# A change to a kernel

A Trainium2 kernel in Tile for eight cores. Each change is traced through the code before it is run; then its result is given, and at the end why.

## The inputs

From the reference program:

~~~python
kernel_name = 'mk_prb_d1_jaxref_r4_2d4126'
~~~

The reference program's inputs, by name, type and shape, before any split over the cores:

~~~text
L0_attn_x: bfloat16 [8, 512, 256]
L0_attn_W_q: bfloat16 [256, 256]
L0_attn_b_q: bfloat16 [256]
L0_attn_W_k: bfloat16 [256, 256]
L0_attn_b_k: bfloat16 [256]
L0_attn_W_v: bfloat16 [256, 256]
L0_attn_b_v: bfloat16 [256]
L0_attn_W_o: bfloat16 [256, 256]
L0_attn_b_o: bfloat16 [256]
L0_attn_rel_k_table: bfloat16 [5, 16]
L0_attn_rel_v_table: bfloat16 [5, 16]
L0_ffn_W_r: bfloat16 [256, 256]
L0_ffn_W_k: bfloat16 [256, 256]
L0_ffn_W_v: bfloat16 [256, 256]
L0_ffn_mu_r: bfloat16 [256]
L0_ffn_mu_k: bfloat16 [256]
~~~

## The kernel

This version passes the check below.

~~~python
import ml_dtypes
import numpy as np
import concourse.replica_groups as rg
from concourse import mybir
from concourse.libnrt import PhysicalAddress
ET = mybir.EngineType
AF = mybir.ActivationFunctionType
ALU = mybir.AluOpType
BF = mybir.dt.bfloat16
F32 = mybir.dt.float32
NCORES = 8
NJ = 4
ORDER = """
warm bn0 mab ag0 mask sq0 bn1 rc0 ag1 xn0 sq1 bcol tbl rc1 tr0 xn1 bn3 tr1 eT0 ag3 ebc eT1 K0 bn2 Q0 eK0 Q1
qA0 vb K1 V0 ag2 eQ1 qB0 rs2 eK1 SC0 qA1 SC1 rvd E0 eV0 misc xn2 wtv xn3 E1 M0 qB1 tr2 emisc qf0 SC2 R eT2 SC3
E2 M1 pdA0 AV0 Q2 pdA1 ewv E3 M2 SC4 eQ2 dgA E4 K2 ma0 qA2 SC5 eK2 wtr peA AV1 E5 V2 qB2 M4 wtk abr0 SC6 abr1
SC7 abk0 E6 abrs pdB0 rr00 eV2 E7 rr01 abk1 pem M5 SC8 mm0 rr10 th0 abks SC9 ma1 E8 rr11 pdB1 M7 md0 kk00 th1
nr0 SC10 nm0 E9 mm1 kk01 ma2 AV4 AV2 E10 ek0 M3 SC11 dgB ma3 E11 AV5 ek20 SC12 M6 AV3 md1 E12 kk10 nr1 M8 SC13
nm1 M9 kk11 peB E13 SC14 ek1 AV8 AV11 mm3 E14 AV10 ek21 SC15 E15 M13 kv0 mm2 SC16 eF0 ot0 E16 AV7 M12 AV6 pz0
AV9 ot1 SC17 M16 SC18 eO1 E17 eO0 md2 pj0 E18 nr2 kv1 M17 yo0 SC19 nm2 X0 pz1 eF1 E19 pj1 AV13 AV14 yo1 AV15
AV17 X1 AV12 md30 AV18 nr30 ot2 AV16 nm30 md31 eO2 AV19 ot30 pz2 nr31 pj2 eO30 pz3 nm31 pj30 yo2 ot31 eO31 X2
pj31 yo3 X3
"""
NC_ = 128 + 8 + 2 + 2
def input_shard_spec():
    return {"L0_attn_x": (("core_a", "core_b", "hbm"), None, None)}
def _consts():
    c = np.zeros((128, NC_), np.float32)
    p = np.arange(128)
    c[p, p] = 1.0
    c[p, 128 + p // 16] = 1.0
    c[:, 136] = (p // 16) % 2 == 0
    c[:, 137] = (p // 16) % 2 == 1
    c[0, 138:140] = -1.0
    c[1, 138] = 1.0
    c[2, 139] = 1.0
    return c.astype(ml_dtypes.bfloat16)
def _addr(arm, rank):
    base = arm.logical - arm.logical % NCORES
    return PhysicalAddress.from_phys(rg.logical_to_physical_core_id(base + rank, trn_type="TRN2"))
def kernel(tc, ins, outs):
    nc = tc.nc
    x, out = ins["L0_attn_x"], outs[0]
    W = {k: ins["L0_attn_W_" + k] for k in "qkvo"}
    B = {k: ins["L0_attn_b_" + k] for k in "qkvo"}
    FW = {k: ins["L0_ffn_W_" + k] for k in "rkv"}
    mu = {k: ins["L0_ffn_mu_" + k] for k in "rk"}
    rk, rv = ins["L0_attn_rel_k_table"], ins["L0_attn_rel_v_table"]
    cdram = nc.inline_tensor(_consts(), name="kconsts")
    V, S, G, T = nc.vector, nc.scalar, nc.gpsimd, nc.tensor
    with (
        tc.sbuf_pool(name="sb", bufs=1) as sb,
        tc.psum_pool(name="pss", bufs=2) as pss,
        tc.psum_pool(name="pso", bufs=1) as pso,
        tc.psum_pool(name="psm", bufs=3) as psm,
        tc.manual_schedule(),
    ):
        def tl(shape, name, dt=BF):
            return sb.tile(shape, dt, name=name)
        def pm(shape, name, dt=F32):
            return psm.tile(shape, dt, name=name, tag="m")
        every = [tl([128, NCORES, 256], f"every{j}") for j in range(NJ)]
        Y = [tl([128, 256], f"y{j}") for j in range(NJ)]
        X = tl([128, 4, 256], "X")
        cst = tl([128, NC_], "cst")
        rows = tl([1, 2, 256], "rows")
        bvb, bo0, rvb = tl([128, 256], "bvb"), tl([128, 256], "bo0"), tl([128, 48], "rvb")
        rkrep = tl([5, 8, 16], "rkrep")
        w = {k: tl([128, 2, 256], "w" + k) for k in "qkvo"}
        fw = {k: tl([128, 2, 256], "fw" + k) for k in "rkv"}
        ident, b8, D = cst[:, 0:128], cst[:, 128:136], cst[0:5, 138:140]
        xv = x[0].rearrange("(j p) c -> p j c", p=128)
        def ld(e, t, src):
            e.dma_start(out=t, in_=src)
        def wsrc(a):
            return a[:, :].rearrange("(a p) d -> p a d", p=128)
        def row(e, i, src):
            ld(e, rows[:, i], src[:].unsqueeze(0))
        ones = tl([128, 512], "ones")
        bqk = tl([128, 2, 2, 128], "bqk")
        V.memset(bqk[:], 0.0)
        G.memset(bo0[:], 0.0)
        S.preload_act_table_set("sqrt_and_others")
        ld(nc.sync, X[:, 0], xv[:, 0])
        ld(nc.scalar, cst[:], cdram[:, :])
        ld(nc.sync, X[:, 1], xv[:, 1])
        ld(nc.sync, w["k"][:], wsrc(W["k"]))
        ld(nc.sync, w["q"][:], wsrc(W["q"]))
        ld(nc.sync, X[:, 2:4], xv[:, 2:4])
        ld(G, bqk[0:1, 1].rearrange("p a b -> p (a b)"), B["k"][:].unsqueeze(0))
        ld(G, bqk[0:1, 0].rearrange("p a b -> p (a b)"), B["q"][:].unsqueeze(0))
        ld(G, bqk[1:2, 1].rearrange("p a (h d) -> p (a h) d", d=16), rk[0:1, :].unsqueeze(1).to_broadcast([1, 16, 16]))
        ld(nc.sync, w["v"][:], wsrc(W["v"]))
        ld(nc.sync, bvb[:], B["v"][:].unsqueeze(0).to_broadcast([128, 256]))
        ld(nc.sync, rvb[:], rv[0:3, :].rearrange("r d -> (r d)").unsqueeze(0).to_broadcast([128, 48]))
        ld(nc.sync, fw["r"][:], wsrc(FW["r"]))
        ld(nc.sync, fw["k"][:], wsrc(FW["k"]))
        row(nc.sync, 0, mu["r"])
        row(nc.sync, 1, mu["k"])
        ld(nc.sync, rkrep[:], rk[:, :].unsqueeze(1).to_broadcast([5, 8, 16]))
        ld(nc.sync, fw["v"][:], wsrc(FW["v"]))
        wov = W["o"][:, :].rearrange("(t g r) d -> t r g d", t=2, g=2)
        for t in range(2):
            ld(nc.sync, w["o"][64 * t : 64 * t + 64], wov[t])
        ld(nc.sync, bo0[0:1], B["o"][:].unsqueeze(0))
        with tc.collective(
            replica_groups=[list(range(NCORES))], shared_outs=[e[:] for e in every], sems=NJ
        ) as cc:
            xnT = tl([128, 2, 514], "xnT")
            KT = tl([128, 2, 514], "KT")
            QAB = tl([128, 2, 2, 512], "QAB")
            VV = tl([128, 4, 2, 16, 17], "VV")
            maskA = tl([128, 2, 256], "maskA")
            eps = tl([128, 1], "eps", F32)
            vb = tl([128, 16, 16], "vb")
            nhalf = tl([128, 2], "nhalf", F32)
            okm = tl([128, 2, 128], "okm", mybir.dt.uint16)
            rvd = tl([128, 2, 17], "rvd")
            OT = tl([128, 4, 2, 128], "OT")
            warm = tl([128, 512], "warm")
            V.memset(warm[:], 0.0)
            V.memset(ones[:], 1.0)
            V.memset(eps[:], 1e-5)
            G.memset(nhalf[:], -0.5)
            G.memset(xnT[:, :, 0:2], 0.0)
            G.memset(KT[:, :, 0:2], 0.0)
            G.memset(VV[:, :, 1, :, 16:17], 1.0)
            G.memset(VV[0:1, 0, 0], 0.0)
            G.memset(rvd[:, :, 16:17], 0.0)
            G.memset(okm[:], 1)
            G.memset(OT[:], 0.0)
            def warmup(n):
                ps = pss.tile([128, 2, 512], F32, name="pswarm", tag="s")
                for i in range(n):
                    T.matmul(ps[:, i % 2], lhsT=warm[:, 0:128], rhs=warm[:], start=True, stop=True, skip_group_check=True)
            st = tl([128, 4, 6], "st", F32)
            mv = tl([128, 4, 2], "mv", F32)
            ve = tl([128, 4], "ve", F32)
            rstd = tl([128, 4], "rstd", F32)
            nmr = tl([128, 4], "nmr", F32)
            xn = tl([128, 4, 256], "xn")
            def stats(j):
                V.bn_stats(st[:, j], X[:, j])
                V.bn_aggr(mv[:, j], st[:, j])
            def rs(j0, n):
                s = slice(j0, j0 + n)
                G.tensor_scalar(ve[:, s], mv[:, s, 1], 1e-5, None, ALU.add)
                G.tensor_tensor(rstd[:, s], ve[:, s], nhalf[:, 0:n], ALU.pow)
            def rs_act(j):
                S.activation(ve[:, j : j + 1], mv[:, j, 1:2], AF.Sqrt, bias=eps[:])
            def xnorm(j):
                V.tensor_scalar(xn[:, j], X[:, j], mv[:, j, 0:1], rstd[:, j : j + 1], ALU.subtract, ALU.mult)
            def xnorm_act(j):
                G.tensor_scalar(nmr[:, j : j + 1], mv[:, j, 0:1], rstd[:, j : j + 1], -1.0, ALU.mult, ALU.mult)
                S.activation(xn[:, j], X[:, j], AF.Identity, bias=nmr[:, j : j + 1], scale=rstd[:, j : j + 1])
            psT_ = {}
            def tr(j0, n):
                ps = psT_[j0] = pm([128, 2, n * 128], "psT", BF)
                for j in range(j0, j0 + n):
                    for c in range(2):
                        T.transpose(
                            ps[:, c, 128 * (j - j0) : 128 * (j - j0) + 128], xn[:, j, 128 * c : 128 * c + 128], ident
                        )
            def eT(j0, n):
                V.tensor_copy(xnT[:, :, 2 + 128 * j0 : 2 + 128 * (j0 + n)], psT_[j0][:])
            mAB = tl([128, 2], "mAB", F32)
            def qk_mm(nm, ps, j0, n):
                bi = "qk".index(nm)
                for t in range(2):
                    if j0 == 0:
                        T.matmul(ps[:, t], lhsT=bqk[:, bi, t], rhs=ones[:, 0 : 128 * n], start=True, stop=False)
                    for c in range(2):
                        T.matmul(
                            ps[:, t], lhsT=w[nm][:, c, 128 * t : 128 * t + 128],
                            rhs=xnT[:, c, 2 + 128 * j0 : 2 + 128 * (j0 + n)], start=(j0 > 0 and c == 0), stop=(c == 1),
                        )
            Qf = tl([128, 2, 512], "Qf")
            bcol = tl([128, 2, 2], "bcol", F32)
            def bcol_pe():
                ps = ps_["bcol"] = pm([128, 2, 2], "psbc")
                for i in range(2):
                    for t in range(2):
                        T.matmul(
                            ps[:, i, t : t + 1], lhsT=bqk[:, i, t], rhs=ones[:, 0:1], start=True, stop=True,
                            skip_group_check=True,
                        )
            def e_bcol():
                V.tensor_copy(bcol[:], ps_["bcol"][:])
            ps_ = {}
            def qk_pe(nm, j0, n):
                if nm == "k" and j0 == 0:
                    ps_["qk0"] = pss.tile([128, 2, 512], F32, name="psqk0", tag="s")
                if j0 == 0:
                    p = ps_["qk0"][:, "kq".index(nm), 0:256].rearrange("p (a b) -> p a b", a=2)
                else:
                    p = pm([128, 2, 128 * n], "ps" + nm)[:]
                ps_[nm, j0] = p
                qk_mm(nm, p, j0, n)
            def ev_k(j0, n):
                s = slice(2 + 128 * j0, 2 + 128 * (j0 + n))
                if j0 == 0:
                    V.tensor_copy(KT[:, :, s], ps_["k", j0])
                else:
                    for t in range(2):
                        V.tensor_scalar(KT[:, t, s], ps_["k", j0][:, t], bcol[:, 1, t : t + 1], None, ALU.add)
            def ev_q(j0, n):
                s = slice(128 * j0, 128 * (j0 + n))
                for t in range(2):
                    V.tensor_scalar(Qf[:, t, s], ps_["q", j0][:, t], bcol[:, 0, t : t + 1], None, ALU.add)
            def q_a(j0, n):
                s = slice(128 * j0, 128 * (j0 + n))
                V.tensor_tensor(QAB[:, 0, :, s], Qf[:, :, s], maskA[:, :, 0 : 128 * n], ALU.mult)
            def q_b(j0, n):
                s = slice(128 * j0, 128 * (j0 + n))
                V.tensor_tensor(QAB[:, 1, :, s], Qf[:, :, s], QAB[:, 0, :, s], ALU.subtract)
            U = [(0, 0, 0), (0, 0, 1)]
            U += [(1, 1, 0), (1, 1, 1), (0, 1, 0), (0, 1, 1)]
            U += [(k, 2, t) for k in (2, 1, 0) for t in range(2)]
            U += [(k, 3, t) for t in range(2) for k in (3, 2, 0, 1)]
            PT = {u: tl([128, 8, 128], f"PT{u[0]}{u[1]}{u[2]}") for u in U}
            pst_ = {}
            def score(u):
                k, j, gp = u
                ps = pss.tile([128, 2, 2, 256], F32, name="pssc", tag="s")
                for t in range(2):
                    for b in range(2):
                        r = 64 * gp + 32 * b
                        T.matmul(
                            ps[:, b, t],
                            lhsT=KT[r : r + 32, t, 2 + 128 * k : 130 + 128 * k],
                            rhs=QAB[r : r + 32, :, t, 128 * j : 128 * j + 128],
                            start=True, stop=True, skip_group_check=True,
                        )
                pst_[u] = ps
            def expu(u):
                k, j, gp = u
                S.activation(
                    PT[u][:].rearrange("p h q -> p (h q)"), pst_[u][:].rearrange("p b t x -> p (b t x)"), AF.Exp, scale=0.25
                )
            def maskp(u):
                k, j, gp = u
                if k == j:
                    G.affine_select(
                        PT[u][:], PT[u][:], [[0, 8], [1, 128]], ALU.is_ge, 0.0, base=-2, channel_multiplier=-1
                    )
                elif k == j - 1:
                    a = PT[u][96:128, :, 0:1]
                    G.affine_select(a, a, [[0, 8], [0, 1]], ALU.is_ge, 0.0, base=30, channel_multiplier=-1)
            po = {}
            def av(u):
                k, j, gp = u
                first = j not in po
                if first:
                    po[j] = pso.tile([128, 272], F32, name="po", tag="o")
                for t in range(2):
                    for b in range(2):
                        for e in range(2):
                            h = 8 * gp + 4 * t + 2 * b + e
                            T.matmul(
                                po[j][:, 17 * h : 17 * h + 17], lhsT=PT[u][:, 4 * b + 2 * t + e],
                                rhs=VV[:, k, 1, h], start=(first and t + b + e == 0), stop=False,
                                skip_group_check=True,
                            )
            def av_md(j, gp=None):
                hs = slice(0, 16) if gp is None else slice(8 * gp, 8 * gp + 8)
                for m in range(2):
                    T.matmul(
                        po[j][:, 17 * hs.start : 17 * hs.stop], lhsT=ident,
                        rhs=md[:, j, m, hs].rearrange("p h d -> p (h d)"),
                        start=False, stop=(m == 1), skip_group_check=True,
                    )
            def hperm(a):
                return a.rearrange("p (t g r) -> p g t r", t=2, g=2)
            def vproj(jp):
                ps = ps_["v", jp] = pm([128, 2, 256], "psv")
                for jj in range(2):
                    j = 2 * jp + jj
                    for c in range(2):
                        T.matmul(
                            ps[:, jj], lhsT=xnT[:, c, 2 + 128 * j : 130 + 128 * j], rhs=hperm(w["v"][:, c]),
                            start=(c == 0), stop=(c == 1),
                        )
            def eV(jp):
                ps = ps_["v", jp]
                V.tensor_tensor(
                    VV[:, 2 * jp : 2 * jp + 2, 1, :, 0:16], ps[:].rearrange("p j (h d) -> p j h d", d=16),
                    vb[:].unsqueeze(1).to_broadcast([128, 2, 16, 16]), ALU.add,
                )
                j0 = 2 * jp
                nc.sync.dma_start(out=VV[1:128, j0 : j0 + 2, 0], in_=VV[0:127, j0 : j0 + 2, 1])
                lo = max(j0, 1)
                nc.sync.dma_start(out=VV[0:1, lo : j0 + 2, 0], in_=VV[127:128, lo - 1 : j0 + 1, 1])
            rd = tl([128, 6], "rd", F32)
            R = tl([128, 2, 8], "R")
            def misc_b():
                ps = ps_["misc"] = pm([128, 8], "psmisc")
                T.matmul(ps[:, 0:2], lhsT=rkrep[:].rearrange("r h d -> r (h d)"), rhs=D, start=True, stop=True)
                for wi in range(2):
                    for c in range(2):
                        T.matmul(
                            ps[:, 2 + 2 * wi + c : 3 + 2 * wi + c], lhsT=rows[:, wi, 128 * c : 128 * c + 128],
                            rhs=ones[0:1, 0:1], start=True, stop=True,
                        )
            def e_misc():
                V.tensor_copy(rd[:], ps_["misc"][:, 0:6])
            def mk_R():
                for m in range(2):
                    V.tensor_scalar(R[:, m], b8, rd[:, m : m + 1], None, ALU.mult)
            pd = tl([128, 2, 2, 512], "pd")
            pe = tl([128, 4, 2, 16], "pe")
            md = tl([128, 4, 2, 16, 17], "md")
            def pdm(hf, m):
                s = slice(256 * hf, 256 * hf + 256)
                V.tensor_tensor(
                    pd[:, m, :, s], Qf[:, :, s], KT[:, :, 1 + m + 256 * hf : 257 + m + 256 * hf], ALU.mult
                )
            def diag_pe(hf):
                ps = pm([128, 2, 2, 16], "pst")
                for jj in range(2):
                    j = 2 * hf + jj
                    s = slice(128 * j, 128 * j + 128)
                    for m in range(2):
                        for t in range(2):
                            o = ps[:, jj, m].rearrange("p (g t r) -> p g t r", g=2, t=2)[:, :, t]
                            T.matmul(o, lhsT=pd[:, m, t, s], rhs=b8, start=True, stop=False, skip_group_check=True)
                            T.matmul(o, lhsT=Qf[:, t, s], rhs=R[:, m], start=False, stop=True, skip_group_check=True)
                ps_["pst", hf] = ps
            def pexp(hf):
                S.activation(pe[:, 2 * hf : 2 * hf + 2], ps_["pst", hf][:], AF.Exp, scale=0.25)
            def md_add(j):
                V.tensor_tensor(md[:, j], VV[:, j], rvd[:].unsqueeze(2).to_broadcast([128, 2, 16, 17]), ALU.add)
            def md_mul(j):
                G.tensor_tensor(md[:, j], md[:, j], pe[:, j].unsqueeze(3).to_broadcast([128, 2, 16, 17]), ALU.mult)
            rl = tl([128, 4, 16], "rl", F32)
            On = tl([128, 4, 16, 16], "On")
            def pov(j):
                return po[j][:].rearrange("p (h d) -> p h d", d=17)
            def nrec(j, hs):
                V.reciprocal(rl[:, j, hs], pov(j)[:, hs, 16])
            def nmul(j, hs):
                V.tensor_tensor(
                    On[:, j, hs], pov(j)[:, hs, 0:16],
                    rl[:, j, hs].unsqueeze(2).to_broadcast([128, hs.stop - hs.start, 16]), ALU.mult,
                )
            def ot(j, cs):
                ps = ps_["ot", j, cs[0]] = pm([128, len(cs), 128], "pot", BF)
                for i, c in enumerate(cs):
                    T.transpose(ps[:, i], On[:, j, 8 * c : 8 * c + 8, :].rearrange("p h d -> p (h d)"), ident)
            def eO(j, cs):
                n = len(cs)
                V.copy_predicated(OT[:, j, cs[0] : cs[0] + n], okm[:, 0:n], ps_["ot", j, cs[0]][:])
            py = {}
            def proj0(j):
                py[j] = pm([128, 256], "py")
                T.matmul(py[j][:], lhsT=ones[:, 0:128], rhs=bo0[:], start=True, stop=False)
                T.matmul(py[j][:], lhsT=ident, rhs=X[:, j], start=False, stop=False)
            def proj(j, cs):
                for c in cs:
                    T.matmul(py[j][:], lhsT=OT[:, j, c], rhs=w["o"][:, c], start=False, stop=(c == 1))
            def yout(j):
                V.tensor_tensor(Y[j][:], py[j][:], F[:, j], ALU.add)
            ov = out[:, :, :].rearrange("b (j p) c -> j p b c", p=128)
            def exchange(j):
                for arm in tc.SwitchCoreId(engines=[ET.Pool, ET.SP], n=128):
                    rank = arm.logical % NCORES
                    root = _addr(arm, 0)
                    if rank != 0:
                        mask = rg.get_dma_mask_from_physical(arm.pa.phys, root.phys)
                        cc.remote_dma(
                            every[j][:, rank, :], Y[j][:], remote_sem=cc.sems[j],
                            pid=root.pnc, routing_id=root.rid, dma_engine_mask=mask,
                        )
                    else:
                        if j == 0:
                            cc.wait_entry_barrier(synchronizes=[])
                        n = 0
                        for r in range(1, NCORES):
                            src = _addr(arm, r)
                            n += bin(rg.get_dma_mask_from_physical(src.phys, arm.pa.phys)).count("1")
                        nc.sync.dma_start(out=ov[j][:, 0], in_=Y[j][:])
                        cc.wait_inc(cc.sems[j], n, acquire=[every[j][:]])
                        nc.sync.dma_start(out=ov[j][:, 1:8], in_=every[j][:, 1:8])
            AB = tl([128, 2, 2, 2, 256], "AB")
            wvT = tl([128, 2, 256], "wvT")
            th = tl([128, 4, 256], "th")
            ka = tl([128, 2, 512], "ka")
            kr = tl([128, 2, 512], "kr")
            F = tl([128, 4, 256], "F")
            def wtr(nm):
                ps = ps_["w", nm] = pm([128, 2, 256], "pswt", BF)
                for a in range(2):
                    for c in range(2):
                        T.transpose(ps[:, c, 128 * a : 128 * a + 128], fw[nm][:, a, 128 * c : 128 * c + 128], ident)
            def e_wv():
                V.tensor_scalar(wvT[:], ps_["w", "v"][:], 0.5, None, ALU.mult)
            def abm(nm, c):
                wi = "rk".index(nm)
                V.tensor_scalar(
                    AB[:, wi, 0, c], ps_["w", nm][:, c], rd[:, 2 + 2 * wi + c : 3 + 2 * wi + c], None, ALU.mult
                )
            def abs_(nm):
                wi = "rk".index(nm)
                V.tensor_tensor(AB[:, wi, 1], ps_["w", nm][:], AB[:, wi, 0], ALU.subtract)
            CP = [(0, 0), (1, 0), (0, 1), (1, 1)]
            def ffn_r(jp, jj):
                if jj == 0:
                    ps_["r", jp] = pm([128, 2, 256], "psr")
                ps = ps_["r", jp]
                if True:
                    j = 2 * jp + jj
                    for i, (c, pv) in enumerate(CP):
                        T.matmul(
                            ps[:, jj], lhsT=xnT[:, c, 2 - pv + 128 * j : 130 - pv + 128 * j], rhs=AB[:, 0, pv, c],
                            start=(i == 0), stop=(i == 3),
                        )
            def th_(jp):
                S.activation(th[:, 2 * jp : 2 * jp + 2], ps_["r", jp][:], AF.Tanh, scale=0.5)
            def ffn_k(dch, hf):
                if hf == 0:
                    ps_["kk", dch] = pm([128, 512], "psk")
                ps = ps_["kk", dch]
                for i, (c, pv) in enumerate(CP[2 * hf : 2 * hf + 2], 2 * hf):
                    T.matmul(
                        ps[:], lhsT=AB[:, 1, pv, c, 128 * dch : 128 * dch + 128], rhs=xnT[:, c, 2 - pv : 514 - pv],
                        start=(i == 0), stop=(i == 3),
                    )
            def e_k(dch):
                V.tensor_scalar(kr[:, dch], ps_["kk", dch][:], 0.0, None, ALU.max)
            def e_k2(dch):
                V.tensor_tensor(ka[:, dch], kr[:, dch], kr[:, dch], ALU.mult)
            def ffn_v(jp):
                ps = ps_["kv", jp] = pm([128, 2, 256], "pskv")
                for jj in range(2):
                    j = 2 * jp + jj
                    for dch in range(2):
                        T.matmul(
                            ps[:, jj], lhsT=ka[:, dch, 128 * j : 128 * j + 128], rhs=wvT[:, dch],
                            start=(dch == 0), stop=(dch == 1),
                        )
            def eF(jp):
                V.scalar_tensor_tensor(
                    F[:, 2 * jp : 2 * jp + 2], th[:, 2 * jp : 2 * jp + 2], 1.0, ps_["kv", jp][:], ALU.add, ALU.mult
                )
            def vbias():
                for t in range(2):
                    V.tensor_tensor(
                        vb[:].rearrange("p (g t r) d -> p g t r d", g=2, t=2)[:, :, t],
                        bvb[:].rearrange("p (t g r d) -> p t g r d", t=2, g=2, d=16)[:, t],
                        rvb[:, 0:16].unsqueeze(1).unsqueeze(1).to_broadcast([128, 2, 4, 16]), ALU.add,
                    )
            def rvdiff():
                V.tensor_tensor(
                    rvd[:, :, 0:16], rvb[:, 16:48].rearrange("p (m d) -> p m d", m=2),
                    rvb[:, 0:16].unsqueeze(1).to_broadcast([128, 2, 16]), ALU.subtract,
                )
            def qf0():
                V.tensor_tensor(Qf[:, :, 0:128], QAB[:, 0, :, 0:128], QAB[:, 1, :, 0:128], ALU.add)
            allh = slice(0, 16)
            hh = (slice(0, 8), slice(8, 16))
            def sb(e, i):
                def f():
                    S.activation(QAB[:, e, :, 0:128], ps_["q", 0], AF.Copy, scale=mAB[:, e : e + 1])
                return f
            ops = {
                "warm": lambda: warmup(7),
                "mab": lambda: V.tensor_copy(mAB[:], cst[:, 136:138]),
                "tbl": lambda: S.preload_act_table_set("exp_and_others"),
                "mask": lambda: V.tensor_scalar(
                    maskA[:], ones[:].rearrange("p (a b) -> p a b", a=2), mAB[:, 0:1], None, ALU.mult
                ),
                "bcol": bcol_pe, "ebc": e_bcol, "rs2": lambda: rs(2, 2),
                "vb": vbias, "rvd": rvdiff, "misc": misc_b, "emisc": e_misc, "R": mk_R, "qf0": qf0,
                "dgA": lambda: diag_pe(0), "dgB": lambda: diag_pe(1), "peA": lambda: pexp(0), "peB": lambda: pexp(1),
                "pem": lambda: G.memset(pe[0:1, 0, 0], 0.0),
                "wtr": lambda: wtr("r"), "wtk": lambda: wtr("k"), "wtv": lambda: wtr("v"), "ewv": e_wv,
                "abrs": lambda: abs_("r"), "abks": lambda: abs_("k"),
                "qA0": sb(0, 0), "qB0": sb(1, 0),
                "qA1": lambda: q_a(1, 1), "qB1": lambda: q_b(1, 1), "qA2": lambda: q_a(2, 2), "qB2": lambda: q_b(2, 2),
            }
            def add(name, fn, *a):
                ops[name] = lambda: fn(*a)
            for j in range(4):
                add(f"bn{j}", V.bn_stats, st[:, j], X[:, j])
                add(f"ag{j}", V.bn_aggr, mv[:, j], st[:, j])
                add(f"xn{j}", xnorm, j)
                add(f"ma{j}", md_add, j)
                add(f"mm{j}", md_mul, j)
                add(f"pz{j}", proj0, j)
                add(f"yo{j}", yout, j)
                add(f"X{j}", exchange, j)
            for j in range(3):
                add(f"md{j}", av_md, j)
                add(f"nr{j}", nrec, j, allh)
                add(f"nm{j}", nmul, j, allh)
                add(f"ot{j}", ot, j, [0, 1])
                add(f"eO{j}", eO, j, [0, 1])
                add(f"pj{j}", proj, j, [0, 1])
            for g in range(2):
                add(f"md3{g}", av_md, 3, g)
                add(f"nr3{g}", nrec, 3, hh[g])
                add(f"nm3{g}", nmul, 3, hh[g])
                add(f"ot3{g}", ot, 3, [g])
                add(f"eO3{g}", eO, 3, [g])
                add(f"pj3{g}", proj, 3, [g])
                add(f"sq{g}", rs_act, g)
                add(f"rc{g}", V.reciprocal, rstd[:, g : g + 1], ve[:, g : g + 1])
                add(f"abr{g}", abm, "r", g)
                add(f"abk{g}", abm, "k", g)
                add(f"V{2 * g}", vproj, g)
                add(f"eV{2 * g}", eV, g)
                add(f"pdA{g}", pdm, 0, g)
                add(f"pdB{g}", pdm, 1, g)
                for h in range(2):
                    add(f"kk{g}{h}", ffn_k, g, h)
                    add(f"rr{g}{h}", ffn_r, g, h)
                add(f"ek{g}", e_k, g)
                add(f"ek2{g}", e_k2, g)
                add(f"th{g}", th_, g)
                add(f"kv{g}", ffn_v, g)
                add(f"eF{g}", eF, g)
            for i, (j, n) in enumerate([(0, 1), (1, 1), (2, 2)]):
                add(f"tr{i}", tr, j, n)
                add(f"eT{i}", eT, j, n)
                for c in "kq":
                    add(f"{c.upper()}{i}", qk_pe, c, j, n)
                add(f"eK{i}", ev_k, j, n)
                add(f"eQ{i}", ev_q, j, n)
            for i, u in enumerate(U):
                add(f"SC{i}", score, u)
                add(f"E{i}", expu, u)
                add(f"M{i}", maskp, u)
                add(f"AV{i}", av, u)
            for name in ORDER.split():
                ops[name]()
~~~

## The check

Each version is built for the chip and then run in the instruction-level simulator with its race detector on. The run must end, and the outputs must be finite and agree with the reference within bounds. A version can fail by a data race, a semaphore race, a deadlock, NaN or inf, wrong values, a read of memory that it has not written, or a refusal by the build. The simulator fills memory that was never written with NaN and refuses most reads of bytes that still belong to an earlier tile. Tile gives a tile its slot at its first write; tiles of one tag take their slots in the order in which the code first writes them, while other ready work may be reordered; a deadlock over slots is found when the kernel is built.

## Change 1, to the kernel above

~~~diff
--- before.py
+++ after.py
@@ -1,3 +1,4 @@
+import math
 import ml_dtypes
 import numpy as np
 import concourse.replica_groups as rg
@@ -10,16 +11,17 @@
 F32 = mybir.dt.float32
 NCORES = 8
 NJ = 4
+LIMIT = 41472.0
 ORDER = """
-warm bn0 mab ag0 mask sq0 bn1 rc0 ag1 xn0 sq1 bcol tbl rc1 tr0 xn1 bn3 tr1 eT0 ag3 ebc eT1 K0 bn2 Q0 eK0 Q1
-qA0 vb K1 V0 ag2 eQ1 qB0 rs2 eK1 SC0 qA1 SC1 rvd E0 eV0 misc xn2 wtv xn3 E1 M0 qB1 tr2 emisc qf0 SC2 R eT2 SC3
-E2 M1 pdA0 AV0 Q2 pdA1 ewv E3 M2 SC4 eQ2 dgA E4 K2 ma0 qA2 SC5 eK2 wtr peA AV1 E5 V2 qB2 M4 wtk abr0 SC6 abr1
-SC7 abk0 E6 abrs pdB0 rr00 eV2 E7 rr01 abk1 pem M5 SC8 mm0 rr10 th0 abks SC9 ma1 E8 rr11 pdB1 M7 md0 kk00 th1
-nr0 SC10 nm0 E9 mm1 kk01 ma2 AV4 AV2 E10 ek0 M3 SC11 dgB ma3 E11 AV5 ek20 SC12 M6 AV3 md1 E12 kk10 nr1 M8 SC13
-nm1 M9 kk11 peB E13 SC14 ek1 AV8 AV11 mm3 E14 AV10 ek21 SC15 E15 M13 kv0 mm2 SC16 eF0 ot0 E16 AV7 M12 AV6 pz0
-AV9 ot1 SC17 M16 SC18 eO1 E17 eO0 md2 pj0 E18 nr2 kv1 M17 yo0 SC19 nm2 X0 pz1 eF1 E19 pj1 AV13 AV14 yo1 AV15
-AV17 X1 AV12 md30 AV18 nr30 ot2 AV16 nm30 md31 eO2 AV19 ot30 pz2 nr31 pj2 eO30 pz3 nm31 pj30 yo2 ot31 eO31 X2
-pj31 yo3 X3
+warm bn0 mab ag0 sq0 bn1 rc0 ag1 xn0 sq1 tbl tr0 rc1 xn1 eT0 tr1 bn2 mask KB1 bn3 K0 xb0 eT1 Q0 ag3 ag2 eK0 K1
+rs2 qA0 QB1 Q1 eK1 qB0 D0 eQ1 D1 SC0 vb qA1 V0 xn3 E0 qB1 xb1 SC1 xn2 misc eV0 tr2 qf0 E1 SC2 emisc eT2 R QB2
+pdA1 KB2 M0 E2 Q2 gR pdA0 SC3 eQ2 wtr M1 E3 SC4 abr0 K2 sQ1 dgA abr1 E4 rvd xb2 eK2 SC5 AV0 M3 abrs AV1 E5 wtk
+pdB1 rr00 qA2 rr01 sk1 peA abk0 qB2 rr10 abk1 th0 rr11 pdB0 M5 abks pem SC6 sk0 th1 sQ0 SC7 ma0 E6 kk00 ma1
+xb3 kk01 E7 dgB mm1 ek0 SC8 V2 peB E8 M7 SC9 eV2 gmm E9 SC10 M4 gr1 M8 kk10 mm0 E10 kk11 SC11 ek1 M9 wtv M6
+E11 md0 ewv SC12 nr0 gtr kv1 nm0 E12 M2 ma2 SC13 eF1 AV4 AV3 E13 mm2 SC14 ma3 ot0 gr2 AV5 AV2 E14 md1 mm3 ifV
+kv0 nr1 SC15 eO0 pz0 M12 SC16 nm1 E15 eF0 pj0 AV8 AV11 E16 AV7 M13 yo0 AV6 SC17 X0 ot1 AV9 E17 M16 AV10 eO1
+md2 SC18 nr2 pz1 pj1 nm2 M17 E18 SC19 yo1 ot2 pz2 AV13 X1 eO2 E19 AV12 AV18 pj2 AV14 AV15 yo2 md30 AV17 X2
+md31 nr30 AV19 nm30 AV16 nr31 nm31 ot30 pz3 eO30 ot31 eO31 pj30 pj31 yo3 X3
 """
 NC_ = 128 + 8 + 2 + 2
 def input_shard_spec():
@@ -64,7 +66,7 @@
         X = tl([128, 4, 256], "X")
         cst = tl([128, NC_], "cst")
         rows = tl([1, 2, 256], "rows")
-        bvb, bo0, rvb = tl([128, 256], "bvb"), tl([128, 256], "bo0"), tl([128, 48], "rvb")
+        bvb, bob, rvb = tl([128, 256], "bvb"), tl([128, 256], "bob"), tl([128, 48], "rvb")
         rkrep = tl([5, 8, 16], "rkrep")
         w = {k: tl([128, 2, 256], "w" + k) for k in "qkvo"}
         fw = {k: tl([128, 2, 256], "fw" + k) for k in "rkv"}
@@ -79,7 +81,6 @@
         ones = tl([128, 512], "ones")
         bqk = tl([128, 2, 2, 128], "bqk")
         V.memset(bqk[:], 0.0)
-        G.memset(bo0[:], 0.0)
         S.preload_act_table_set("sqrt_and_others")
         ld(nc.sync, X[:, 0], xv[:, 0])
         ld(nc.scalar, cst[:], cdram[:, :])
@@ -93,6 +94,7 @@
         ld(nc.sync, w["v"][:], wsrc(W["v"]))
         ld(nc.sync, bvb[:], B["v"][:].unsqueeze(0).to_broadcast([128, 256]))
         ld(nc.sync, rvb[:], rv[0:3, :].rearrange("r d -> (r d)").unsqueeze(0).to_broadcast([128, 48]))
+        ld(nc.sync, bob[:], B["o"][:].unsqueeze(0).to_broadcast([128, 256]))
         ld(nc.sync, fw["r"][:], wsrc(FW["r"]))
         ld(nc.sync, fw["k"][:], wsrc(FW["k"]))
         row(nc.sync, 0, mu["r"])
@@ -102,7 +104,6 @@
         wov = W["o"][:, :].rearrange("(t g r) d -> t r g d", t=2, g=2)
         for t in range(2):
             ld(nc.sync, w["o"][64 * t : 64 * t + 64], wov[t])
-        ld(nc.sync, bo0[0:1], B["o"][:].unsqueeze(0))
         with tc.collective(
             replica_groups=[list(range(NCORES))], shared_outs=[e[:] for e in every], sems=NJ
         ) as cc:
@@ -164,49 +165,41 @@
             def eT(j0, n):
                 V.tensor_copy(xnT[:, :, 2 + 128 * j0 : 2 + 128 * (j0 + n)], psT_[j0][:])
             mAB = tl([128, 2], "mAB", F32)
-            def qk_mm(nm, ps, j0, n):
-                bi = "qk".index(nm)
+            def qk_bias(nm, j0, n):
+                qk_tile(nm, j0, n)
                 for t in range(2):
-                    if j0 == 0:
-                        T.matmul(ps[:, t], lhsT=bqk[:, bi, t], rhs=ones[:, 0 : 128 * n], start=True, stop=False)
+                    T.matmul(
+                        ps_[nm, j0][:, t], lhsT=bqk[:, "qk".index(nm), t], rhs=ones[:, 0 : 128 * n],
+                        start=(t == 0), stop=False, skip_group_check=True,
+                    )
+            def qk_mm(nm, j0, n):
+                ps = ps_[nm, j0]
+                for t in range(2):
                     for c in range(2):
                         T.matmul(
                             ps[:, t], lhsT=w[nm][:, c, 128 * t : 128 * t + 128],
-                            rhs=xnT[:, c, 2 + 128 * j0 : 2 + 128 * (j0 + n)], start=(j0 > 0 and c == 0), stop=(c == 1),
+                            rhs=xnT[:, c, 2 + 128 * j0 : 2 + 128 * (j0 + n)],
+                            start=False, stop=(c == 1), skip_group_check=True,
                         )
             Qf = tl([128, 2, 512], "Qf")
-            bcol = tl([128, 2, 2], "bcol", F32)
-            def bcol_pe():
-                ps = ps_["bcol"] = pm([128, 2, 2], "psbc")
-                for i in range(2):
-                    for t in range(2):
-                        T.matmul(
-                            ps[:, i, t : t + 1], lhsT=bqk[:, i, t], rhs=ones[:, 0:1], start=True, stop=True,
-                            skip_group_check=True,
-                        )
-            def e_bcol():
-                V.tensor_copy(bcol[:], ps_["bcol"][:])
             ps_ = {}
+            def qk_tile(nm, j0, n):
+                if j0 == 0:
+                    if "qk0" not in ps_:
+                        ps_["qk0"] = pss.tile([128, 2, 512], F32, name="psqk0", tag="s")
+                    ps_[nm, j0] = ps_["qk0"][:, "kq".index(nm), 0:256].rearrange("p (a b) -> p a b", a=2)
+                else:
+                    ps_[nm, j0] = pm([128, 2, 128 * n], "ps" + nm)[:]
             def qk_pe(nm, j0, n):
-                if nm == "k" and j0 == 0:
-                    ps_["qk0"] = pss.tile([128, 2, 512], F32, name="psqk0", tag="s")
                 if j0 == 0:
-                    p = ps_["qk0"][:, "kq".index(nm), 0:256].rearrange("p (a b) -> p a b", a=2)
-                else:
-                    p = pm([128, 2, 128 * n], "ps" + nm)[:]
-                ps_[nm, j0] = p
-                qk_mm(nm, p, j0, n)
+                    qk_bias(nm, j0, n)
+                qk_mm(nm, j0, n)
             def ev_k(j0, n):
                 s = slice(2 + 128 * j0, 2 + 128 * (j0 + n))
-                if j0 == 0:
-                    V.tensor_copy(KT[:, :, s], ps_["k", j0])
-                else:
-                    for t in range(2):
-                        V.tensor_scalar(KT[:, t, s], ps_["k", j0][:, t], bcol[:, 1, t : t + 1], None, ALU.add)
+                V.tensor_copy(KT[:, :, s], ps_["k", j0])
             def ev_q(j0, n):
                 s = slice(128 * j0, 128 * (j0 + n))
-                for t in range(2):
-                    V.tensor_scalar(Qf[:, t, s], ps_["q", j0][:, t], bcol[:, 0, t : t + 1], None, ALU.add)
+                V.tensor_copy(Qf[:, :, s], ps_["q", j0])
             def q_a(j0, n):
                 s = slice(128 * j0, 128 * (j0 + n))
                 V.tensor_tensor(QAB[:, 0, :, s], Qf[:, :, s], maskA[:, :, 0 : 128 * n], ALU.mult)
@@ -305,7 +298,7 @@
                 V.tensor_copy(rd[:], ps_["misc"][:, 0:6])
             def mk_R():
                 for m in range(2):
-                    V.tensor_scalar(R[:, m], b8, rd[:, m : m + 1], None, ALU.mult)
+                    G.tensor_scalar(R[:, m], b8, rd[:, m : m + 1], None, ALU.mult)
             pd = tl([128, 2, 2, 512], "pd")
             pe = tl([128, 4, 2, 16], "pe")
             md = tl([128, 4, 2, 16, 17], "md")
@@ -314,17 +307,20 @@
                 V.tensor_tensor(
                     pd[:, m, :, s], Qf[:, :, s], KT[:, :, 1 + m + 256 * hf : 257 + m + 256 * hf], ALU.mult
                 )
+            def diag_j(ps, j, first=True):
+                s = slice(128 * j, 128 * j + 128)
+                for t in range(2):
+                    o = ps.rearrange("p m (g t r) -> p t m g r", g=2, t=2)[:, t]
+                    T.matmul(
+                        o, lhsT=Qf[:, t, s], rhs=R[:].rearrange("p m (g r) -> p m g r", g=2), start=(first and t == 0), stop=False,
+                        skip_group_check=True,
+                    )
+                    for m in range(2):
+                        T.matmul(o[:, m], lhsT=pd[:, m, t, s], rhs=b8, start=False, stop=True, skip_group_check=True)
             def diag_pe(hf):
-                ps = pm([128, 2, 2, 16], "pst")
+                ps = ps_["pst", hf] = pm([128, 2, 2, 16], "pst")
                 for jj in range(2):
-                    j = 2 * hf + jj
-                    s = slice(128 * j, 128 * j + 128)
-                    for m in range(2):
-                        for t in range(2):
-                            o = ps[:, jj, m].rearrange("p (g t r) -> p g t r", g=2, t=2)[:, :, t]
-                            T.matmul(o, lhsT=pd[:, m, t, s], rhs=b8, start=True, stop=False, skip_group_check=True)
-                            T.matmul(o, lhsT=Qf[:, t, s], rhs=R[:, m], start=False, stop=True, skip_group_check=True)
-                ps_["pst", hf] = ps
+                    diag_j(ps[:, jj], 2 * hf + jj, jj == 0)
             def pexp(hf):
                 S.activation(pe[:, 2 * hf : 2 * hf + 2], ps_["pst", hf][:], AF.Exp, scale=0.25)
             def md_add(j):
@@ -350,10 +346,12 @@
                 n = len(cs)
                 V.copy_predicated(OT[:, j, cs[0] : cs[0] + n], okm[:, 0:n], ps_["ot", j, cs[0]][:])
             py = {}
+            xb = tl([128, 4, 256], "xb")
+            def xbias(j):
+                G.tensor_tensor(xb[:, j], X[:, j], bob[:], ALU.add)
             def proj0(j):
                 py[j] = pm([128, 256], "py")
-                T.matmul(py[j][:], lhsT=ones[:, 0:128], rhs=bo0[:], start=True, stop=False)
-                T.matmul(py[j][:], lhsT=ident, rhs=X[:, j], start=False, stop=False)
+                T.matmul(py[j][:], lhsT=ident, rhs=xb[:, j], start=True, stop=False)
             def proj(j, cs):
                 for c in cs:
                     T.matmul(py[j][:], lhsT=OT[:, j, c], rhs=w["o"][:, c], start=False, stop=(c == 1))
@@ -425,8 +423,8 @@
                         start=(i == 0), stop=(i == 3),
                     )
             def e_k(dch):
-                V.tensor_scalar(kr[:, dch], ps_["kk", dch][:], 0.0, None, ALU.max)
-            def e_k2(dch):
+                ps = ps_["kk", dch][:]
+                V.tensor_scalar(kr[:, dch], ps, 0.0, None, ALU.max)
                 V.tensor_tensor(ka[:, dch], kr[:, dch], kr[:, dch], ALU.mult)
             def ffn_v(jp):
                 ps = ps_["kv", jp] = pm([128, 2, 256], "pskv")
@@ -443,21 +441,118 @@
                 )
             def vbias():
                 for t in range(2):
-                    V.tensor_tensor(
+                    G.tensor_tensor(
                         vb[:].rearrange("p (g t r) d -> p g t r d", g=2, t=2)[:, :, t],
                         bvb[:].rearrange("p (t g r d) -> p t g r d", t=2, g=2, d=16)[:, t],
                         rvb[:, 0:16].unsqueeze(1).unsqueeze(1).to_broadcast([128, 2, 4, 16]), ALU.add,
                     )
             def rvdiff():
-                V.tensor_tensor(
+                G.tensor_tensor(
                     rvd[:, :, 0:16], rvb[:, 16:48].rearrange("p (m d) -> p m d", m=2),
                     rvb[:, 0:16].unsqueeze(1).to_broadcast([128, 2, 16]), ALU.subtract,
                 )
             def qf0():
-                V.tensor_tensor(Qf[:, :, 0:128], QAB[:, 0, :, 0:128], QAB[:, 1, :, 0:128], ALU.add)
+                G.tensor_tensor(Qf[:, :, 0:128], QAB[:, 0, :, 0:128], QAB[:, 1, :, 0:128], ALU.add)
+            sqk = tl([128, 2, 2, 512], "sqk")
+            R2 = tl([128, 16], "R2")
+            red = tl([128, 3], "red")
+            m3 = tl([1, 3], "m3", F32)
+            bound = tl([1, 1], "bound", F32)
+            safe = tl([1, 1], "safe", mybir.dt.int32)
+            def sq_k(t):
+                G.tensor_tensor(sqk[:, 1, t], KT[:, t, 2:514], KT[:, t, 2:514], ALU.mult)
+            def sq_q(t):
+                V.tensor_tensor(sqk[:, 0, t], Qf[:, t], Qf[:, t], ALU.mult)
+            def g_rel():
+                r = R[:].rearrange("p m h -> p (m h)")
+                V.tensor_tensor(R2[:], r, r, ALU.mult)
+            def g_norms():
+                ps = ps_["gn"] = pm([128, 3, 4, 16], "psgn")
+                T.matmul(
+                    ps[:, 2], lhsT=ones[:, 0:128], rhs=R2[:].unsqueeze(1).to_broadcast([128, 4, 16]),
+                    start=True, stop=True, skip_group_check=True,
+                )
+                for i in range(2):
+                    for t in range(2):
+                        for j in range(4):
+                            T.matmul(
+                                ps[:, i, j, 8 * t : 8 * t + 8], lhsT=sqk[:, i, t, 128 * j : 128 * j + 128], rhs=b8,
+                                start=False, stop=True, skip_group_check=True,
+                            )
+            def g_max():
+                V.tensor_reduce(red[:], ps_["gn"][:].rearrange("p a j h -> p a (j h)"), mybir.AxisListType.X, ALU.max)
+            def g_tr():
+                ps = ps_["gt"] = pm([1, 3, 128], "psgt")
+                for i in range(3):
+                    T.matmul(
+                        ps[:, i], lhsT=red[:, i : i + 1], rhs=ident, start=(i == 0), stop=True, skip_group_check=True
+                    )
+            def g_flag():
+                V.tensor_reduce(m3[:], ps_["gt"][:], mybir.AxisListType.X, ALU.max)
+                V.scalar_tensor_tensor(bound[:], m3[:, 1:2], m3[:, 2:3], m3[:, 0:1], ALU.add, ALU.mult)
+                V.tensor_scalar(safe[:], bound[:], LIMIT, None, ALU.is_le)
+            def slow_path():
+                dsc, Z, ebase = tl([128, 2, 16], "dsc", F32), tl([128, 514], "Z", F32), tl([128, 514], "ebase", F32)
+                mx, ls, P = tl([128, 1], "mx", F32), tl([128, 1], "ls", F32), tl([128, 512], "Pslow")
+                PTs, dv, o1, o2 = tl([128, 4, 128], "PTs"), tl([128, 2, 16], "dv", F32), tl([128, 16], "o1", F32), tl([128, 16, 16], "o2")
+                G.memset(ebase[:], math.e)
+                for j in range(4):
+                    n = 128 * (j + 1)
+                    ps = pm([128, 2, 16], "psd")
+                    diag_j(ps[:], j)
+                    V.tensor_copy(dsc[:], ps[:])
+                    if j == 0:
+                        V.memset(dsc[0:1, 0], -1e30)
+                    for h in range(16):
+                        g, t, b, e = h // 8, h // 4 % 2, h // 2 % 2, h % 2
+                        r = 64 * g + 32 * b
+                        ps = pss.tile([128, 2, 512], F32, name="pssl", tag="s")
+                        T.matmul(
+                            ps[:, 0, 0:n], lhsT=QAB[r : r + 32, e, t, 128 * j : 128 * j + 128],
+                            rhs=KT[r : r + 32, t, 2 : 2 + n], start=True, stop=True, skip_group_check=True,
+                        )
+                        V.tensor_scalar(Z[:, 0:n], ps[:, 0, 0:n], 0.25, None, ALU.mult)
+                        G.affine_select(
+                            Z[:, 0:n], Z[:, 0:n], [[-1, n]], ALU.is_ge, -1e30, base=128 * j - 2, channel_multiplier=1
+                        )
+                        V.tensor_scalar(Z[:, n : n + 2], dsc[:, :, h], 0.25, None, ALU.mult)
+                        z = Z[:, 0 : n + 2]
+                        V.tensor_reduce(mx[:], z, mybir.AxisListType.X, ALU.max)
+                        V.tensor_scalar(z, z, mx[:], None, ALU.subtract)
+                        G.tensor_tensor(z, ebase[:, 0 : n + 2], z, ALU.pow)
+                        V.tensor_reduce(ls[:], z, mybir.AxisListType.X, ALU.add)
+                        V.reciprocal(ls[:], ls[:])
+                        V.tensor_scalar(z, z, ls[:], None, ALU.mult)
+                        V.tensor_copy(P[:, 0:n], Z[:, 0:n])
+                        pt = pm([128, j + 1, 128], "psp", BF)
+                        for k in range(j + 1):
+                            T.transpose(pt[:, k], P[:, 128 * k : 128 * k + 128], ident)
+                        V.tensor_copy(PTs[:, 0 : j + 1], pt[:])
+                        pa = pm([128, 16], "psa")
+                        for k in range(j + 1):
+                            T.matmul(pa[:], lhsT=PTs[:, k], rhs=VV[:, k, 1, h, 0:16], start=(k == 0), stop=(k == j))
+                        V.tensor_tensor(dv[:], VV[:, j, :, h, 0:16], rvd[:, :, 0:16], ALU.add)
+                        V.scalar_tensor_tensor(o1[:], dv[:, 0], Z[:, n : n + 1], pa[:], ALU.mult, ALU.add)
+                        V.scalar_tensor_tensor(o2[:, h], dv[:, 1], Z[:, n + 1 : n + 2], o1[:], ALU.mult, ALU.add)
+                    pt = pm([128, 2, 128], "pso2", BF)
+                    for c in range(2):
+                        T.transpose(pt[:, c], o2[:, 8 * c : 8 * c + 8].rearrange("p h d -> p (h d)"), ident)
+                    V.tensor_copy(OT[:, j], pt[:])
+                G.memset(okm[:], 0)
+            def guard():
+                r = nc.values_load(
+                    safe[:], engines=(ET.DVE, ET.PE, ET.Pool), min_val=0, max_val=1,
+                    skip_runtime_bounds_check_because="a comparison writes it: 0 or 1",
+                )
+                with tc.If(r != 1, preferred_fallthrough_block=False, name="slow"):
+                    slow_path()
+            def dummy(n):
+                ps = pm([128, 512], "psdum")
+                for i in range(n):
+                    T.matmul(ps[:], lhsT=warm[:, 0:128], rhs=warm[:], start=True, stop=True, skip_group_check=True)
             allh = slice(0, 16)
             hh = (slice(0, 8), slice(8, 16))
-            def sb(e, i):
+            def qmask0(e):
                 def f():
                     S.activation(QAB[:, e, :, 0:128], ps_["q", 0], AF.Copy, scale=mAB[:, e : e + 1])
                 return f
@@ -465,16 +560,16 @@
                 "warm": lambda: warmup(7),
                 "mab": lambda: V.tensor_copy(mAB[:], cst[:, 136:138]),
                 "tbl": lambda: S.preload_act_table_set("exp_and_others"),
-                "mask": lambda: V.tensor_scalar(
+                "mask": lambda: G.tensor_scalar(
                     maskA[:], ones[:].rearrange("p (a b) -> p a b", a=2), mAB[:, 0:1], None, ALU.mult
                 ),
-                "bcol": bcol_pe, "ebc": e_bcol, "rs2": lambda: rs(2, 2),
+                "rs2": lambda: rs(2, 2),
                 "vb": vbias, "rvd": rvdiff, "misc": misc_b, "emisc": e_misc, "R": mk_R, "qf0": qf0,
                 "dgA": lambda: diag_pe(0), "dgB": lambda: diag_pe(1), "peA": lambda: pexp(0), "peB": lambda: pexp(1),
                 "pem": lambda: G.memset(pe[0:1, 0, 0], 0.0),
                 "wtr": lambda: wtr("r"), "wtk": lambda: wtr("k"), "wtv": lambda: wtr("v"), "ewv": e_wv,
                 "abrs": lambda: abs_("r"), "abks": lambda: abs_("k"),
-                "qA0": sb(0, 0), "qB0": sb(1, 0),
+                "qA0": qmask0(0), "qB0": qmask0(1),
                 "qA1": lambda: q_a(1, 1), "qB1": lambda: q_b(1, 1), "qA2": lambda: q_a(2, 2), "qB2": lambda: q_b(2, 2),
             }
             def add(name, fn, *a):
@@ -486,6 +581,7 @@
                 add(f"ma{j}", md_add, j)
                 add(f"mm{j}", md_mul, j)
                 add(f"pz{j}", proj0, j)
+                add(f"xb{j}", xbias, j)
                 add(f"yo{j}", yout, j)
                 add(f"X{j}", exchange, j)
             for j in range(3):
@@ -514,7 +610,6 @@
                     add(f"kk{g}{h}", ffn_k, g, h)
                     add(f"rr{g}{h}", ffn_r, g, h)
                 add(f"ek{g}", e_k, g)
-                add(f"ek2{g}", e_k2, g)
                 add(f"th{g}", th_, g)
                 add(f"kv{g}", ffn_v, g)
                 add(f"eF{g}", eF, g)
@@ -523,6 +618,9 @@
                 add(f"eT{i}", eT, j, n)
                 for c in "kq":
                     add(f"{c.upper()}{i}", qk_pe, c, j, n)
+                if j:
+                    for c in "kq":
+                        add(f"{c.upper()}B{i}", qk_bias, c, j, n)
                 add(f"eK{i}", ev_k, j, n)
                 add(f"eQ{i}", ev_q, j, n)
             for i, u in enumerate(U):
@@ -530,5 +628,11 @@
                 add(f"E{i}", expu, u)
                 add(f"M{i}", maskp, u)
                 add(f"AV{i}", av, u)
+            for t in range(2):
+                add(f"sk{t}", sq_k, t)
+                add(f"sQ{t}", sq_q, t)
+            ops.update(gR=g_rel, gmm=g_norms, gr1=g_max, gtr=g_tr, gr2=g_flag, ifV=guard)
+            for i in range(10):
+                add(f"D{i}", dummy, 1)
             for name in ORDER.split():
                 ops[name]()
~~~

### Trace

1. Hunks in order.
 - `LIMIT` and a new `ORDER`, which fixes every queue and the order of first writes in tags m (3 slots), s (2) and o (1).
 - `bo0` becomes `bob`, a broadcast load to 128 partitions.
 - `qk_bias`, `qk_tile`, `qk_mm`: bias matmul split off for all j0; `bcol` gone; `ev_k`/`ev_q` become copies.
 - `mk_R`, `vbias`, `rvdiff`, `qf0`, `mask` move to GpSimd.
 - `diag_j`: one start per `pst` bank, R for both m in one matmul.
 - `xbias` into `xb`; `proj0` reads it. `e_k2` folds into `e_k`.
 - A guard: `sqk`, `R2`, m tiles `psgn` and `psgt`, `red`, `m3`, `bound`, `safe`, then `tc.If` around `slow_path`.
 - `sb` renamed `qmask0`; `psdum` matmuls added.

2. Are all new names written before use? `bob` is written whole by one DMA. `xb0` to `xb3` all stand before `pz0` to `pz3`, and each `xb{j}` fills `xb[:, j]`. KB1, QB1, QB2 and KB2 precede K1, Q1, Q2 and K2, so `ps_[nm, j0]` exists when `qk_mm` looks it up. For j0 = 0 `qk_pe` calls `qk_bias` itself. Closed by those tokens.

3. Does `start=(t == 0)` lose a sum? K0 uses bank 0 of `psqk0`, and Q0 bank 1 (512 fp32 per middle index). K1 is 2×128 fp32 = 1 KiB, K2 is 2×256 = 2 KiB: one bank each. The bias at t=0 clears the bank's bits and overwrites; t=1 finds them clear and overwrites; the four weight matmuls have `start=False` and add. The Trainium skill's PSUM page gives that rule: the first-matmul flag clears a whole bank over the written quadrants, later matmuls overwrite where the bit is clear. No second start falls in a bank, so both halves survive.

4. `diag_j`: `ps[:, jj]` is [128,2,16]; the rearranged `o` is [128, m=2, g=2, r=4], 16 columns, matching R as [128,2,2,4]. Start falls only on jj=0, t=0. At t=1 and at jj=1 the columns have clear bits, so R's product overwrites and then `pd` adds onto it. `dgA` follows R, pdA1, pdA0, eQ2 and qf0; `dgB` follows pdB1 and pdB0, both after eK2. Sound.

5. `g_norms`: 3×4×16 fp32 = 768 bytes. The i=2 matmul starts, the 16 others write disjoint 8-column blocks without start. i=0,1, t=0,1 and j=0..3 cover all 128 remaining columns, so `g_max` reads nothing unwritten. `sqk` comes from sQ1, sk1, sk0, sQ0, all before gmm; `R2` from gR. `g_tr` makes [1,3,128], starting at i=0 only, all 384 columns written. `g_max` is a max, not a sum, so its bf16 `red` accumulates nothing. `m3`, `bound`, `safe` all start at partition 0, and only one tensor operand is ever in PSUM.

6. Can tag m deadlock? Live tiles, first write to last reader:
 - tr0, eT0 releases; tr1, KB1 (2 live); eT1; QB1 with k1 (2); eK1; D0 with q1 (2); eQ1; D1; V0.
 - misc with v (2); eV0; tr2 with misc (2); emisc, eT2; QB2, KB2 (2); eQ2; wtr (2); dgA with k2 and wtr (3); eK2, abrs leave pst.
 - wtk, rr00 (3: pst, wk, r0); peA frees pst; rr10 (3: wk, r0, r1); th0, abks, th1 empty it.
 - kk00, dgB (2); ek0; V2 with pst (2); peB, eV2; gmm, gr1; kk10, ek1; wtv, ewv; gtr, kv1 (2); eF1; ot0 with gt (2); gr2.
 - ifV with only `pot` live; kv0 (2); eO0; pz0 with kv0 (2); eF0, yo0; ot1, eO1; pz1, yo1; ot2, pz2 (2); eO2, yo2; ot30, pz3 (2); eO30; ot31 (2); eO31; yo3.
 The fourth tile never begins before a release that stands earlier in `ORDER`. No cycle.

7. Tags s and o. warm and `psqk0` take the two s slots. SC0 reuses warm's; SC1 waits for eK0, qA0, qB0, all earlier. After that SC_n needs E_(n-2): SC7 follows E5, SC8 follows E6, SC16 follows E14, SC18 follows E16, SC19 follows E17. For o: AV4 (j=1) follows nr0 and nm0; AV8 (j=2) follows nr1 and nm1; AV13 (j=3) follows nr2 and nm2. Closed.

8. Does any reordered consumer precede its producer? AV2 follows M2; AV4 M4; AV6 M6; AV13 M13; AV17 M17; AV19 E19. `md31` precedes AV19 and AV16, yet nr31 follows AV16, and accumulation commutes; AV18 had already written part of that half and the first start was AV13's, so nothing is cleared again. md0 follows mm0, which follows pem and peA. md30 follows mm3 and AV12 to AV15. SC2 follows eK1, qA1, qB1; SC6 follows eK2, qA2, qB2. yo0 follows eF0; yo2 follows eF1. kv1 follows ek0, ek1, ewv. Both `sq` precede `tbl`.

9. GpSimd moves: `R` reads `cst` and `rd`; `mask` reads `ones` and `mAB`; `vb`, `rvd`, `qf0`, `xb`, `sk` read SBUF tiles only. The skill's PSUM page bars GpSimd from PSUM, and none of these touches it. They work partition by partition, so the warning about separate Q7 cores does not bite.

10. The If. `safe` is written by gr2 before ifV. The branch uses VectorE, TensorE and GpSimd, the three engines loaded; it holds no DMA and no ScalarE call. Does `tl` inside still see the pool? The old `def sb` would have rebound the name `sb`; it is now `qmask0`, so `sb.tile` works. Inside, m has two slots besides `pot`: psd ends at the dsc copy, psp at PTs, psa at o1, so at most two are live with in-order release. s: E13 and E14 precede ifV. Matmuls have at most 512 columns; GpSimd touches Z, ebase and okm in SBUF only.

11. Are both outcomes right? If taken, OT is written whole and `okm` becomes 0, so each `eO`, all after ifV, leaves OT alone. If not taken, `okm` is 1 and the fast path fills OT. LIMIT: sqrt(2·41472)·0.25 = 72, and exp(72) is finite in fp32 and bf16. The slow branch fills `Z` to n+2 before reading. The `tc.If` keywords and `values_load` are not defined in the printed lines, so their acceptance is unseen.

12. Values: X plus bias is rounded to bf16 once more in `xb`, about 0.4% at worst of one term; K and Q biases remain bf16 products. New SBUF is about 16 KiB per partition, far from a limit: the PT tiles take 40 KiB and `every` 16 KiB.

13. Weighing: no fault found. The riskiest access is the branch's write to OT and okm against later `eO` calls; `ORDER` places ifV before eO0 and Tile tracks those tiles. Residual doubt lies in the build of the branch. The forecast is a pass.

Verdict before the run: it passes the check (chance of passing: 77 in 100).

### Result

The version deadlocked.

~~~text
concourse.bass_interp.DeadlockException: Deadlock detected!
Tile psd_671 (needed by I-659, BassTileConditionalBlock from kernel.py::547) is waiting for a slot of tag 'm' of pool 'psm' (bufs=3); only 1 of that tag's slots is held (by pot_628), but this control-flow block can't start until as many are free as its body uses.
If the tiles on a line above must be live at the same time, raise bufs= for their tag or give some of them another tag.
Core 0, ins I-2322, InstMatmult from kernel.py::434 deadlocked waiting for instruction I-659, BassTileConditionalBlock from kernel.py::547 to start in instruction I-2322
Core 0, ins I-2322, InstMatmult from kernel.py::434 deadlocked waiting for instruction I-2317, InstMatmult from kernel.py::539 to start in instruction I-2322
Core 0, ins I-2323, InstMatmult from kernel.py::434 deadlocked waiting for instruction I-2317, InstMatmult from kernel.py::539 to start in instruction I-2323
Core 0, ins I-2323, InstMatmult from kernel.py::434 deadlocked waiting for instruction I-2322, InstMatmult from kernel.py::434 to start in instruction I-2323
Core 0, ins I-2324, InstMatmult from kernel.py::434 deadlocked waiting for instruction I-2323, InstMatmult from kernel.py::434 to start in instruction I-2324
Core 0, ins I-2326, InstReciprocal from kernel.py::335 deadlocked waiting for instruction I-659, BassTileConditional
~~~

## Trying a fix

The message says that the If block needs a slot of tag `m` for `psd_671`, that `pot_628` holds one of the three, and that the block starts only when as many are free as its body uses. Two are free, so the body counts as using all three: `psd`, `psp`, `psa` and `pso2` rotate through the tag. Steps 6 and 10 counted only tiles live at once. `ORDER` writes `pot` in `ot0`, before `ifV`, while its only reader `eO0` stands after it. That reader must wait for the block, which writes `OT` and `okm`; the block waits for `pot`. With the body as it is, a repair has to leave tag `m` empty at `ifV`. Moving `eO0` forward would let it fill `OT` ahead of the slow result, so `ot0` has to move behind `ifV`.

~~~diff
--- before.py
+++ after.py
@@ -19,6 +19,6 @@
 pdB1 rr00 qA2 rr01 sk1 peA abk0 qB2 rr10 abk1 th0 rr11 pdB0 M5 abks pem SC6 sk0 th1 sQ0 SC7 ma0 E6 kk00 ma1
 xb3 kk01 E7 dgB mm1 ek0 SC8 V2 peB E8 M7 SC9 eV2 gmm E9 SC10 M4 gr1 M8 kk10 mm0 E10 kk11 SC11 ek1 M9 wtv M6
-E11 md0 ewv SC12 nr0 gtr kv1 nm0 E12 M2 ma2 SC13 eF1 AV4 AV3 E13 mm2 SC14 ma3 ot0 gr2 AV5 AV2 E14 md1 mm3 ifV
-kv0 nr1 SC15 eO0 pz0 M12 SC16 nm1 E15 eF0 pj0 AV8 AV11 E16 AV7 M13 yo0 AV6 SC17 X0 ot1 AV9 E17 M16 AV10 eO1
+E11 md0 ewv SC12 nr0 gtr kv1 nm0 E12 M2 ma2 SC13 eF1 AV4 AV3 E13 mm2 SC14 ma3 gr2 AV5 AV2 E14 md1 mm3 ifV
+ot0 kv0 nr1 SC15 eO0 pz0 M12 SC16 nm1 E15 eF0 pj0 AV8 AV11 E16 AV7 M13 yo0 AV6 SC17 X0 ot1 AV9 E17 M16 AV10 eO1
 md2 SC18 nr2 pz1 pj1 nm2 M17 E18 SC19 yo1 ot2 pz2 AV13 X1 eO2 E19 AV12 AV18 pj2 AV14 AV15 yo2 md30 AV17 X2
 md31 nr30 AV19 nm30 AV16 nr31 nm31 ot30 pz3 eO30 ot31 eO31 pj30 pj31 yo3 X3
~~~

At `ifV` the last `m` tiles are released by `eF1` and `gr2`, so all three slots are free. Both `s` slots are free too, since `E13` and `E14` stand earlier. After the block `pot` and `pskv` are live until `eO0` releases `pot`, and `pz0` makes two again. `ot0` still follows `nm0` and precedes `eO0`. The remaining risk is a fault in the branch or after it that the deadlock hid; it weighs little. Chance of passing: 86 in 100.

The patched version passed the check.

The run confirms that the deadlock is gone and the outputs pass; the patched version was not run on a chip. The patch cures the fault for the check and keeps the change whole. It gives up transposing `On[:, 0]` ahead of the branch. "`ot0` has to move behind `ifV`" is false: with `eO0` also ahead of `ifV`, a taken branch would still overwrite `OT` whole. Untried, that is another place to mend.

## Why change 1 failed

The rule comes from the message: a Tile control-flow block whose tiles of a tag are all first written inside it, as here, starts only when its whole slot demand in that tag is free, however few of those tiles overlap inside. If the slots held across the block leave fewer free than that, enough of them must be released by something that does not wait for the block. Before the change the kernel had no `tc.If`, so `eO0` had no block to wait for, and every tag `m` tile took its slot singly, behind releases that stood earlier in `ORDER`.

On a chip. The build stops while the instructions are being ordered, so no program exists and nothing reaches a chip.

The trace in hindsight. Step 10 went wrong in its conclusion: it set "at most two are live with in-order release" against "m has two slots besides `pot`" and took that for enough. It treated the branch as straight-line code that takes its slots one by one. Steps 11 and 13 then relied on `ifV` standing before `eO0` for a right `OT`, without asking what `eO0` releases.

Step 6 had recorded "ifV with only `pot` live", which the message confirms. Asking there which instruction frees `pot`, and what that instruction reads and writes, would have exposed the wait. Step 6's "No cycle" never included the body's own demand.

The patched version leaves the body as it was and passes, so the fault was the tile held across the block together with the body's use of all three slots, and not the slow path's own use of the tag alone.

Step 12's 16 KiB of new SBUF is high: the new tiles add to about 12.9 KiB before padding, led by `sqk` 4096, `Z` and `ebase` 2056 each and `xb` 2048 bytes. It changes nothing.

To carry over. When a Tile `If` body takes tiles from a tag used outside, compare all the slots its body takes with those free at its start. Where too few are free, check that enough of the held ones are released by instructions that do not themselves depend on the block.
